# A change to a kernel

A Trainium2 kernel in raw Bass. Each change is traced through the code before it is run; then its result is given, and at the end why.

## The inputs

From the reference program:

~~~python
kernel_name = 'mk_xattn_seq_d2_seqx_r4_4d7997'
~~~

The reference program's inputs, by name, type and shape:

~~~text
x: float32 [64, 128, 256]
ctx_1024: float32 [64, 128, 256]
L0_xattn_ln_q_g: float32 [256]
L0_xattn_ln_q_b: float32 [256]
L0_xattn_ln_k_g: float32 [256]
L0_xattn_ln_k_b: float32 [256]
L0_xattn_ln_v_g: float32 [256]
L0_xattn_ln_v_b: float32 [256]
L0_xattn_Wq: float32 [16, 64, 256]
L0_xattn_Wk: float32 [16, 64, 256]
L0_xattn_Wv: float32 [16, 64, 256]
L0_xattn_fc_w: float32 [256, 1024]
L0_xattn_fc_b: float32 [256]
L0_xattn_rel_bias: float32 [1023]
L0_xattn_ln2_g: float32 [256]
L0_xattn_ln2_b: float32 [256]
L0_xattn_W1: float32 [1024, 256]
L0_xattn_b1: float32 [1024]
L0_xattn_W2: float32 [256, 1024]
L0_xattn_b2: float32 [256]
L1_xattn_Wq: float32 [256, 256]
L1_xattn_bq: float32 [256]
L1_xattn_Wk: float32 [256, 16]
L1_xattn_bk: float32 [16]
L1_xattn_Wv: float32 [256, 16]
L1_xattn_bv: float32 [16]
L1_xattn_Wo: float32 [256, 256]
L1_xattn_bo: float32 [256]
L1_xattn_Wg: float32 [512, 256]
L1_xattn_bg: float32 [256]
L1_xattn_rms_w: float32 [256]
~~~

## The kernel

This version passes the check below. Parts that the changes do not touch are left out, as marked.

~~~python
from contextlib import ExitStack
import numpy as np
import concourse.bass as bass
from concourse import mybir
F32 = mybir.dt.float32
F32R = mybir.dt.float32r
ALU = mybir.AluOpType
ACT = mybir.ActivationFunctionType
P = 128
HI, LO = 0, 1
BANKS, BANK = 8, 512
class Bank:
    tile, giver = None, None
    def __getitem__(self, key):
        return self.tile[key]
    def give(self, token):
        self.giver = token
class Step:
    def __init__(self, engine, name, value, by, work, after, place):
        self.engine, self.name, self.value, self.by, self.work = engine, name, value, by, work
        self.after, self.place = after, place
class Steps:
    ENGINES = ("sync", "tensor", "vector", "scalar", "gpsimd")
    TABLE = {"gelu": "gelu", "exps0": "exp", "exps1": "exp", "tanh": "exp"}
    LENGTH = dict(
        x_turned=0.43, c_turned=0.43, rawc_turned=0.43, h_turned=0.43, x2_turned=0.43, proj_qk=1.31, proj_v=1.31,
        proj_kv1=1.2, proj_q1=1.75, scores=1.0, scores1=0.45, probs0_turned=0.43, probs1_turned=0.43, pv=1.0,
        pv1=1.0, fc=1.35, w1=1.35, w2=1.45, out_mm=2.6, center=0.43,
score_max0=0.85, score_max1=0.85, neg_max0=0.08, neg_max1=0.08, sum_inv0=0.1, sum_inv1=0.1, k_out=0.8, v_out=0.6, probs0_out_v=0.6, probs1_out_v=0.6, o_lo=0.6, x_lo=0.6, c_lo=0.6, h_lo=0.6,
        hid_hi=0.6, hid_lo=1.15, o1_out=0.33, k1_out=0.25, ag=0.6, gate=0.15, x_hat=0.4, x1=0.6, x2=0.6,
        ln0_stats=0.6, ln2_stats=0.3, x_norm=0.33, c_norm=0.33, h_norm=0.33, kblock_lo=1.05, q1_lo=1.6,
# ... lines 32 to 38 stand in the diff
    ISSUE = 0.1
    def __init__(self, nc, ctx, tiles):
        self.nc, self.ctx, self.tiles = nc, ctx, tiles
        self.sem, self.count, self.engine_of = {}, {}, {}
        self.steps = []
        self.queue = {e: [] for e in self.ENGINES}
        self.place = 0.0
    def step(self, engine, name, work, after=(), by=1):
        if name not in self.sem:
            self.sem[name] = self.ctx.enter_context(self.nc.semaphore(name))
            self.count[name], self.engine_of[name] = 0, engine
        assert self.engine_of[name] == engine
        self.count[name] += by
        after = [token for token in after if token is not None]
        self.steps.append(Step(engine, name, self.count[name], by, work, after, self.place))
        return name, self.count[name]
    def order(self):
# ... lines 56 to 63 left out
        free = [(0.0, i, None) for i in range(len(self.tiles))]
# ... lines 65 to 78 left out
        while left:
# ... lines 80 to 100 left out
            for t in s.after:
                if not isinstance(t, Bank):
                    waits.append(t)
                elif t.tile is None:
# ... lines 105 to 107 left out
                    if last_reader is not None:
                        waits.append(last_reader)
            if token in freed_by:
                free.append((ends[token] + self.HANDOVER, freed_by[token].index, token))
            self.queue[s.engine].append((s, waits))
        self.clock = clock
    def load(self, name, work, after=()):
        return self.step("sync", name, work, after, by=16)
    def replay(self, engine, eng):
        passed = {}
        for s, waits in self.queue[engine]:
            for name, value in waits:
                if passed.get(name, 0) < value:
                    passed[name] = value
                    eng.wait_ge(self.sem[name], value)
            s.work(eng).then_inc(self.sem[s.name], s.by)
def two_block_xattn(nc, t):
    NBATCH, SEQ, D = t["x"].shape
    GROUP = 2
    NG = NBATCH // GROUP
    KD = D // P
    TOK = GROUP * SEQ
    F = t["wq_t"].shape[1]
    H0 = 16
    HS = F // H0
    NC_F = F // P
    QUAD = BANK // SEQ
    NQ = H0 // QUAD
    QC = QUAD * HS // P
    QW = QUAD * HS
    H1 = 16
    HD = D // H1
    HPC = P // HD
# ... lines 141 to 147 left out
    with ExitStack() as ctx:
        S = Steps(nc, ctx, [ctx.enter_context(nc.psum_tensor(f"bank{i}", [P, BANK], F32)) for i in range(BANKS)])
        step, load = S.step, S.load
        def sb(name, shape, dt=F32):
            return ctx.enter_context(nc.sbuf_tensor(name, shape, dt))
        wq = sb("wq", [P, 2, KD, F], F32R)
        wk = sb("wk", [P, 2, KD, F], F32R)
        wv = sb("wv", [P, 2, KD, F], F32R)
        wfc = sb("wfc", [P, 2, NC_F, D], F32R)
# ... lines 157 to 168 stand in the diff
        winb = sb("winb", [P, SEQ])
        block_of = sb("block_of", [P, HPC])
        head_of = sb("head_of", [P, QUAD])
        ones = sb("ones", [P, P])
        half_exp = sb("half_exp", [P, 4])
# ... lines 174 to 188 stand in the diff
        normed = sb("normed", [P, NT, D])
        stats = sb("stats", [P, 4, 6])
        moments = sb("moments", [P, 4, 2])
        rstd = sb("rstd", [P, 4])
        stats2 = sb("stats2", [P, GROUP, 6])
        moments2 = sb("moments2", [P, GROUP, 2])
        rstd2 = sb("rstd2", [P, GROUP])
        xT = sb("xT", [P, 2, KD, TOK], F32R)
        cT = sb("cT", [P, 2, KD, TOK], F32R)
        hT = sb("hT", [P, 2, KD, TOK], F32R)
        rawcT = sb("rawcT", [P, KD, TOK])
# ... lines 200 to 203 left out
        NS = 4
        soft = sb("soft", [P, NS, QUAD, SEQ])
        softT = sb("softT", [P, NS, QUAD, SEQ])
# ... lines 207 to 211 left out
        HH = NC_F // 2
        hid = sb("hid", [P, HH, TOK])
        hidS = sb("hidS", [P, 2, HH, TOK], F32R)
        x2T = sb("x2T", [P, KD, TOK])
        UW = QUAD * HD
# ... lines 217 to 229 left out
        sumsq = sb("sumsq", [P, 1])
        rrms = sb("rrms", [P, 1])
        def f32(ap):
            return ap.bitcast(F32)
        def mm3(pe, out, stat, mov, first, last, **kw):
# ... lines 235 to 263 stand in the diff
            pool.memset(ident[:], 0.0)
            pool.memset(center[:], -1.0 / SEQ)
            pool.memset(winb[:], 0.0)
            pool.memset(block_of[:], 1.0)
            return pool.memset(vpad[:], 0.0)
        filled = step("gpsimd", "filled", pool_consts)
        def pool_select(pool):
# ... lines 271 to 276 left out
            return pool.affine_select(out=block_of[:], in_=block_of[:], compare_op=ALU.is_ge, fill=0.0, base=0,
                                      pattern=[[-HD, HPC]], channel_multiplier=1)
        selected = step("gpsimd", "selected", pool_select, [filled])
        def pool_select2(pool):
            pool.affine_select(out=winb[:], in_=winb[:], compare_op=ALU.is_ge, fill=MASKED,
                               base=WINDOW_HALF, pattern=[[-1, SEQ]], channel_multiplier=1)
            return pool.affine_select(out=block_of[:], in_=block_of[:], compare_op=ALU.is_ge, fill=0.0,
                                      base=HD - 1, pattern=[[HD, HPC]], channel_multiplier=-1)
# ... lines 285 to 344 stand in the diff
        col_read = [None, None]
# ... lines 346 to 364 stand in the diff
                for k in range(KD):
# ... lines 366 to 372 stand in the diff
        bank = Bank()
# ... lines 374 to 395 stand in the diff
                for i, src in enumerate(sources):
                    last = v.bn_stats(st[:, i, :], src)
                return last
            a = step("vector", f"{tag}_stats", bn, after)
            def aggregate(v):
# ... lines 401 to 430 left out
        def fetch(g):
            s = g % 2
            done["x", (g,)] = load(f"load_x{s}", lambda sp: sp.dma_start(
                X[:, s, :, :], t["x"][g * GROUP:(g + 1) * GROUP].rearrange("b t d -> t b d")), [of("x1", g - 2)])
            done["c", (g,)] = load("load_c", lambda sp: sp.dma_start(
                C[:], t["ctx"][g * GROUP:(g + 1) * GROUP].rearrange("b t d -> t b d")),
                [of("c_norm", g - 1), of("rawc_turned", g - 1)])
        def front_stats(g):
            s = g % 2
            done["ln", (g,)] = layernorm_stats(
                "ln0", [X[:, s, b, :] for b in range(GROUP)] + [C[:, b, :] for b in range(GROUP)],
                stats, moments, rstd, [of("x", g), of("c", g), of("x_norm", g - 1), of("c_norm", g - 1)])
        def front_norm(g, which):
            name = "xc"[which]
            pieces, tokens = [], []
            for b in range(GROUP):
                src = X[:, g % 2, b, :] if which == 0 else C[:, b, :]
                slot, token = normalise(name, src, moments, rstd, which * GROUP + b, [of("ln", g)])
                pieces.append(slot)
                tokens.append(token)
            done[name + "_norm", (g,)] = tokens[-1]
            state[name, g] = pieces
        def front_turn(g, which):
            name, dst = "xc"[which], (xT, cT)[which]
            pieces = state.pop((name, g))
            bank, turned = to_feature_major(name, [normed[:, s, :] for s in pieces], [of(name + "_norm", g)])
# ... lines 457 to 459 left out
            lo = split_out(name, bank, lambda part: dst[:, part, :, :].rearrange("p k n -> p (k n)"), turned, readers)
            done[name + "T", (g,)] = lo
        def turn_raw(g):
            bank, turned = to_feature_major("rawc", [C[:, b, :] for b in range(GROUP)], [of("c", g)])
            done["rawc_turned", (g,)] = turned
            done["raw", (g,)] = step("scalar", "rawc_copy", lambda a: a.copy(
                rawcT[:].rearrange("p k n -> p (k n)"), bank[:]),
                                     [turned, of("proj_kv1", g - 1)])
            bank.give(done["raw", (g,)])
        def proj_kv1(g):
# ... lines 470 to 482 stand in the diff
            done["v1", (g,)] = step("vector", "k1_out", lambda v: v.tensor_tensor(
                v1[:, g % NK1, :, :], bank[:, TOK:TOK + GROUP * HD].rearrange("p (b e) -> p b e", b=GROUP),
                bv1[:].unsqueeze(1).broadcast_to([P, GROUP, HD]), ALU.add), [of("vpad", g - NK1, GROUP - 1)])
            bank.give(done["v1", (g,)])
        def proj_qk(g, Q):
            s = Q % 2
            for w, src, dst, bias, name in ((wq, xT, qT, bq, "q"), (wk, cT, kT, bk, "k")):
                bank = Bank()
                def mms(pe, w=w, src=src, bank=bank):
                    for c in range(QC):
                        cols = slice((Q * QC + c) * P, (Q * QC + c + 1) * P)
                        for k in range(KD):
# ... lines 495 to 501 stand in the diff
                        for c in range(QC):
                            i = Q * QC + c
# ... lines 504 to 510 stand in the diff
                            i = Q * QC + c
# ... lines 512 to 518 stand in the diff
        def prev_quad(g, Q):
            n = g * NQ + Q - 2
            return n // NQ, n % NQ
        def last_unit(g, Q):
            return g, 2 * Q + 1
        def proj_v(g, Q):
            s = Q % 2
            bank = Bank()
            def mms(pe):
                for b in range(GROUP):
                    for k in range(KD):
# ... lines 530 to 536 stand in the diff
        def biased_max(bank, bias_tile, scale, scored, slot):
            def add_max(v):
                for h in range(QUAD):
# ... lines 540 to 546 stand in the diff
        def exponentials(key):
            slot, scale, m = state[key]
            def exps(a):
                for h in range(QUAD):
                    last = a.activation(soft[:, slot, h, :], soft[:, slot, h, :], ACT.Exp,
                                        bias=neg_max[:, slot, h:h + 1], scale=scale,
                                        accum_out=row_sum[:, slot, h:h + 1])
                return last
            state[key] = (slot, step("scalar", "exps" + key[0][1], exps, [m]))
        def divide(key):
            slot, e = state[key]
            r = step("vector", "sum_inv" + key[0][1], lambda v: v.reciprocal(inv_sum[:, slot, :], row_sum[:, slot, :]), [e])
            state[key] = (slot, step("gpsimd", "norm_" + key[0], lambda p: p.tensor_tensor(
                soft[:, slot, :, :], soft[:, slot, :, :],
                inv_sum[:, slot, :].unsqueeze(2).broadcast_to([P, QUAD, SEQ]), ALU.mult), [e, r]))
        def turn_probs(block, slot, normed_token, on_scalar):
            bank = Bank()
            def transposes(pe):
                for h in range(QUAD):
# ... lines 566 to 577 stand in the diff
        def tiles(m):
            return m // 2, m % 2 * HS, [(c, b) for c in range(QC) for b in range(GROUP)]
        def scores(g, m):
            Q, r, which = tiles(m)
            s = Q % 2
            bank = Bank()
            def mms(pe):
                for h, (c, b) in enumerate(which):
# ... lines 586 to 588 left out
            mm = done["scores", (g, m)] = step("tensor", "scores", mms, [of("q", g, Q), of("k", g, Q), bank])
# ... lines 590 to 594 left out
        def pv0(g, Q):
            s = Q % 2
            bank = Bank()
            units = [(slot, token, r) for slot, token, r in
                     (state.pop(("a0", g, m)) + (tiles(m)[1],) for m in (2 * Q, 2 * Q + 1))]
            def mms(pe):
                for h, (c, b) in enumerate(tiles(2 * Q)[2]):
                    col = (b * QC + c) * SEQ
                    for slot, _, r in units:
                        last = pe.matmul(bank[r:r + HS, col:col + SEQ], V[:, s, b, c * P + r:c * P + r + HS],
                                         softT[:, slot, h, :], start=True, stop=True)
# ... lines 606 to 612 stand in the diff
            if Q == 0:
                state["fc"] = Bank()
            bank = state["fc"]
            token = state["oT"]
            def mms(pe):
                for b in range(GROUP):
                    for c in range(QC):
                        last = mm3(pe, bank[:, b * D:(b + 1) * D], lambda part: OT[:, part, b, c, :],
# ... lines 621 to 627 stand in the diff
            bank = state["fc"]
            xb = step("gpsimd", "x_plus_fcb", lambda p: p.tensor_tensor(
                X[:, s, :, :], X[:, s, :, :], fcb[:].unsqueeze(1).broadcast_to([P, GROUP, D]), ALU.add),
# ... lines 631 to 637 stand in the diff
            for b in range(GROUP):
                slot, token = normalise("h", xs[:, b, :], moments2, rstd2, b, [rs])
                pieces.append(slot)
                tokens.append(token)
            done["x1b", (g,)] = step("gpsimd", "x1_plus_b2", lambda p: p.tensor_tensor(
                xs, xs, b2[:].unsqueeze(1).broadcast_to([P, GROUP, D]), ALU.add), [tokens[-1], consts])
            state["h", g] = (pieces, tokens)
        def turn_h(g):
            pieces, tokens = state.pop(("h", g))
            bank, turned = to_feature_major("h", [normed[:, s, :] for s in pieces], tokens)
            for s in pieces:
                scratch_free[s] = turned
            lo = split_out("h", bank, lambda part: hT[:, part, :, :].rearrange("p k n -> p (k n)"), turned, [of("w1", g - 1, 1)])
            done["hT", (g,)] = lo
        def mlp_in(g, half, pair):
            bank = Bank()
            first = half * HH + pair * 2
            def mms(pe):
                for c in range(2):
                    for k in range(KD):
                        last = mm3(pe, bank[:, c * TOK:(c + 1) * TOK],
# ... lines 659 to 671 stand in the diff
            flat = hid[:].rearrange("p c n -> p (c n)")
            act = step("scalar", "gelu", lambda a: a.activation(flat, flat, ACT.Gelu), [state["hid"]])
            hi = step("vector", "hid_hi", lambda v: v.tensor_copy(
                hidS[:, HI, :, :].rearrange("p c n -> p (c n)"), flat), [act, state.get("w2_read")])
            lo = step("vector", "hid_lo", lambda v: v.tensor_tensor(
                hidS[:, LO, :, :].rearrange("p c n -> p (c n)"), flat,
                f32(hidS[:, HI, :, :]).rearrange("p c n -> p (c n)"), ALU.subtract), [hi, act])
            state["hid_read"] = lo
            state["hidS"] = lo
        def mlp_out(g, half, b):
            if half == 0 and b == 0:
                state["w2"] = Bank()
            bank = state["w2"]
            def mms(pe):
                for c in range(HH):
                    last = mm3(pe, bank[:, b * D:(b + 1) * D], lambda part: hidS[:, part, c, b * SEQ:(b + 1) * SEQ],
# ... lines 688 to 694 stand in the diff
            x2 = done["x2", (g,)] = step("vector", "x2", lambda v: v.tensor_tensor(flat, bank[:], flat, ALU.add),
                                         [state["w2_read"], of("x1b", g)])
            bank.give(x2)
        def turn_x2(g):
            bank, turned = to_feature_major("x2", [x1[:, g % 2, b, :] for b in range(GROUP)], [of("x2", g)])
            token = done["x2T", (g,)] = step("scalar", "x2_out", lambda a: a.copy(
                x2T[:].rearrange("p k n -> p (k n)"), bank[:]),
                                             [turned, of("out_mm", g - 1, GROUP - 1)])
            bank.give(token)
        def proj_q1(g):
            bank = Bank()
            def mms(pe):
# ... lines 707 to 711 left out
            mm = step("tensor", "proj_q1", mms, [of("x2T", g), bank, consts])
            halves = [(u, u // 2, slice(u % 2 * UW, u % 2 * UW + UW), slice((1 - u % 2) * UW, (2 - u % 2) * UW))
                      for u in range(NU1)]
            free = of("scores1", g - 1, GROUP - 1, NU1 - 1)
            def hi(a):
# ... lines 717 to 747 left out
        def scores1(g, b, u):
            bank = Bank()
            rows, cols = slice(u % 2 * UW, u % 2 * UW + UW), slice(b * SEQ, (b + 1) * SEQ)
            def mms(pe):
                pe.matmul(bank[:], qS[rows, u, cols], kblock[rows, LO, :, :], start=True, stop=False)
                return pe.matmul(bank[:], qS[:, u, cols], kblock[:, HI, :, :], start=False, stop=True)
            mm = done["scores1", (g, b, u)] = step("tensor", "scores1", mms, [of("q1", g), of("kblock", g, b), bank])
# ... lines 755 to 759 left out
        def pv1(g, b, c):
            if c == 0:
                state["o1"] = Bank()
            bank = state["o1"]
            units = [(slot, token, i * UW) for i, (slot, token) in
                     enumerate(state.pop(("a1", g, b, 2 * c + i)) for i in range(2))]
            def mms(pe):
                for h in range(QUAD):
                    for slot, _, r in units:
                        last = pe.matmul(bank[r:r + UW, c * SEQ:(c + 1) * SEQ], vpad[:, h * UW:(h + 1) * UW],
                                         softT[:, slot, h, :], start=(h == 0), stop=(h == QUAD - 1))
                return last
# ... lines 772 to 778 stand in the diff
                    o1T[:].rearrange("p c n -> p (c n)"), bank[:, 0:KD * SEQ]), [mm, of("out_mm", pg, pb)])
                bank.give(token)
        def out_mm(g, b):
            bank = Bank()
            def mms(pe):
                pe.matmul(bank[:], o1T[:, 0, :], wog[:, 0, :], start=True, stop=False)
                for k in range(KD):
# ... lines 786 to 792 stand in the diff
            bank.give(a0)
            th = step("scalar", "tanh", lambda a: a.activation(gate[:], ag[:, D:2 * D], ACT.Tanh, scale=0.5),
                      [a0, of("mix1", pg, pb)])
            df = step("gpsimd", "mix", lambda p: p.tensor_tensor(ag[:, 0:D], ag[:, 0:D], x1[:, g % 2, b, :], ALU.subtract),
                      [a0, of("mix2", pg, pb)])
            g1 = step("vector", "gate", lambda v: v.tensor_scalar(gate[:], gate[:], 0.5, 0.5, ALU.mult, ALU.add), [th])
            g2 = step("gpsimd", "mix", lambda p: p.tensor_tensor(gate[:], gate[:], ag[:, D:2 * D], ALU.mult), [g1])
            m1 = done["mix1", (g, b)] = step("gpsimd", "mix", lambda p: p.tensor_tensor(
                ag[:, 0:D], ag[:, 0:D], gate[:], ALU.mult), [g2, df])
# ... lines 802 to 825 left out
        work = []
        def spread(start, span, pieces):
            work.extend((start + i * span / len(pieces), piece) for i, piece in enumerate(pieces))
# ... lines 829 to 874 left out
        def block1_pieces(g):
            pieces = [lambda: (spread_k(g, 0), spread_v(g, 0)), lambda: turn_x2(g), lambda: proj_q1(g)]
            units = [(b, u) for b in range(GROUP) for u in range(NU1)]
            for n in range(len(units) + 4):
                if n < len(units):
# ... lines 880 to 882 left out
                    if u == NU1 - 1 and b + 1 < GROUP:
                        pieces.append(lambda b=b: spread_k(g, b + 1))
                if n % 2 == 1 and 0 <= n - 3 < len(units):
                    b, u = units[n - 3]
                    pieces.append(lambda b=b, u=u: pv1(g, b, u // 2))
                    if u // 2 == KD - 1 and b + 1 < GROUP:
                        pieces.append(lambda b=b: spread_v(g, b + 1))
                if 1 <= n and n - 1 < len(units):
                    b, u = units[n - 1]
                    pieces.append(lambda b=b, u=u: turn1(g, b, u))
                if 4 <= n and units[n - 4][1] == NU1 - 1:
# ... lines 894 to 900 stand in the diff
            spread(n, 1.0, attention_pieces(n))
        for g in range(NG):
            start = (g + 1) * UNITS + 3.0
            spread(start, MLP_SPAN, mlp_pieces(g))
            spread(start + MLP_SPAN, BLOCK1_SPAN, block1_pieces(g))
        for S.place, piece in sorted(work, key=lambda w: w[0]):
            piece()
        S.order()
        name, value = done["stored", (NBATCH - 1,)]
        fin = [(S.sem[name], value)]
        block = ctx.enter_context(nc.Block())
        @block.sync
        def _(eng):
            S.replay("sync", eng)
            for sem, value in fin:
                eng.wait_ge(sem, value)
        @block.tensor
        def _(eng):
            S.replay("tensor", eng)
        @block.vector
        def _(eng):
            S.replay("vector", eng)
        @block.scalar
        def _(eng):
            S.replay("scalar", eng)
        @block.gpsimd
        def _(eng):
            S.replay("gpsimd", eng)
def kernel(x, ctx_1024, **w):
    import concourse.bacc as bacc
    from concourse.bass_utils import run_bass_kernel_spmd
    D = x.shape[2]
    T = x.shape[1]
    a = {k.replace("L0_xattn_", "0").replace("L1_xattn_", "1"): v for k, v in w.items()}
    rel = a["0rel_bias"]
# ... lines 936 to 951 stand in the diff
    for name, v in arrays.items():
        v = np.ascontiguousarray(v)
        ins[f"in_{name}"] = v
        tensors[name] = nc.dram_tensor(f"in_{name}", v.shape, mybir.dt.from_np(v.dtype), kind="ExternalInput").ap()
    tensors["out"] = nc.dram_tensor("out_0", x.shape, F32, kind="ExternalOutput").ap()
# ... lines 957 to 959 left out
~~~

## The check

Each version is built for the chip and then run in the instruction-level simulator with its race detector on. The run must end, and the outputs must be finite and agree with the reference within bounds. A version can fail by a data race, a semaphore race, a deadlock, NaN or inf, wrong values, a read of memory that it has not written, or a refusal by the build. The simulator fills memory that was never written with NaN and refuses most reads of bytes that still belong to an earlier tile.

## Change 1, to the kernel above

~~~diff
--- before.py
+++ after.py
@@ -32,7 +32,8 @@
         exps0=1.7, exps1=1.7, q_out=0.72, probs0_out_s=0.48, probs1_out_s=0.48, o_hi=0.48, x_hi=0.48, c_hi=0.48, h_hi=0.48, hid_out=0.72, gelu=2.25,
         q1_out=1.43, x2_out=0.48, rawc_copy=0.48, tanh=0.31, square=0.4, y_out=0.26,
         norm_a0=1.0, norm_a1=1.0, kblock=1.0, vpad=0.33, mix=0.69, rrms=0.46, ln0_rstd=0.96, ln2_rstd=0.63,
-        x_plus_fcb=1.23, x1_plus_b2=1.23, load_x0=2.5, load_x1=2.5, load_c=2.5, store=2.5)
+        x_plus_fcb=1.23, x1_plus_b2=1.23, raw0=5.0, raw1=5.0, raw2=5.0, raw3=5.0, raw4=5.0, consts=14.0, cols_in=2.2, bias_mm=3.3, folded=0.85, wo_wg=0.85, bcol_made=0.2, bias=0.1, filled=1.6, selected=1.0,
+        w_hi=1.0, w_lo=1.2, load_x0=2.5, load_x1=2.5, load_c=2.5, store=2.5)
     TABLE_LOAD = 1.3
     HANDOVER = 0.15
     PATIENCE = 0.1
@@ -157,12 +158,19 @@
         w1 = sb("w1", [P, 2, KD, F], F32R)
         w2 = sb("w2", [P, 2, NC_F, D], F32R)
         wq1 = sb("wq1", [P, KD, D])
-        wkv1 = sb("wkv1", [P, 2, KD, HD])
-        wk1 = sb("wk1", [P, KD, P])
+        wkv1 = sb("wkv1", [P, KD, P + HD])
         wog = sb("wog", [P, KD, 2 * D])
         wgx = sb("wgx", [P, KD, D])
-        gains = sb("gains", [P, 3 + 1, KD])
-        shifts = sb("shifts", [P, 3 + 1, KD])
+        NORMS = 4
+        cols = sb("cols", [P, t["cols"].shape[1]])
+        at = iter(np.cumsum([0] + 2 * NORMS * [KD] + [NC_F, KD, KD, 1]).tolist())
+        first = [next(at) for _ in range(2 * NORMS + 5)]
+        gains = [cols[:, first[i]:first[i + 1]] for i in range(NORMS)]
+        shifts = [cols[:, first[NORMS + i]:first[NORMS + i + 1]] for i in range(NORMS)]
+        b1, bq1, bo_col, bk1 = (cols[:, first[2 * NORMS + i]:first[2 * NORMS + i + 1]] for i in range(4))
+        rows = sb("rows", [P, 5 * D + HD])
+        fcb, b2, bog, rmsw, bv1 = (rows[:, i:j] for i, j in (
+            (0, D), (D, 2 * D), (2 * D, 4 * D), (4 * D, 5 * D), (5 * D, 5 * D + HD)))
         ident = sb("ident", [P, P])
         center = sb("center", [P, P])
         relb = sb("relb", [P, SEQ])
@@ -174,15 +182,6 @@
         bq = sb("bq", [P, NC_F])
         bk = sb("bk", [P, NC_F])
         bv = sb("bv", [P, NC_F])
-        b1 = sb("b1", [P, NC_F])
-        bq1 = sb("bq1", [P, KD])
-        bk1 = sb("bk1", [P, 1])
-        bo_col = sb("bo_col", [P, KD])
-        fcb = sb("fcb", [P, D])
-        b2 = sb("b2", [P, D])
-        bog = sb("bog", [P, 2 * D])
-        bv1 = sb("bv1", [P, HD])
-        rmsw = sb("rmsw", [P, D])
         X = sb("X", [P, 2, GROUP, D])
         C = sb("C", [P, GROUP, D])
         NT = 4
@@ -235,29 +234,18 @@
             pe.matmul(out, stat(LO), mov(HI), start=first, stop=False, **kw)
             pe.matmul(out, stat(HI), mov(LO), start=False, stop=False, **kw)
             return pe.matmul(out, stat(HI), mov(HI), start=False, stop=last, **kw)
-        def bcast(ap):
-            return ap.partition_broadcast(P)
-        small = []
-        for i, n in enumerate(("ln_q", "ln_k", "ln_v", "ln2")):
-            small.append((gains[:, i, :], t[n + "_g"]))
-            small.append((shifts[:, i, :], t[n + "_b"]))
-        small += [(relb[:], t["rel"]), (fcb[:], bcast(t["fc_b"])), (b2[:], bcast(t["b2"])),
-                  (b1[:], t["b1"]), (bq1[:], t["bq1"]), (bo_col[:], t["bo_col"]),
-                  (bog[:, 0:D], bcast(t["bo"])), (bog[:, D:2 * D], bcast(t["bg"])),
-                  (bv1[:], bcast(t["bv1"])), (rmsw[:], bcast(t["rms_w"])),
-                  (wq1[:], t["wq1"].rearrange("(k p) n -> p k n", p=P)),
-                  (wkv1[:, 0, :, :], t["wk1"].rearrange("(k p) n -> p k n", p=P)),
-                  (wkv1[:, 1, :, :], t["wv1"].rearrange("(k p) n -> p k n", p=P)),
-                  (wog[:, :, 0:D], t["wo"].rearrange("(k p) n -> p k n", p=P)),
-                  (wgx[:], t["wg"][D:2 * D, :].rearrange("(k p) n -> p k n", p=P))]
-        small += [(bk1[HD * j:HD * (j + 1), :], t["bk1"].rearrange("(p o) -> p o", o=1)) for j in range(HPC)]
-        def load_small(sp):
-            for dst, src in small[:-1]:
-                sp.dma_start(dst, src).then_inc(S.sem["consts"], 16)
-            return sp.dma_start(*small[-1])
-        S.sem["consts"] = ctx.enter_context(nc.semaphore("consts"))
-        S.count["consts"], S.engine_of["consts"] = 16 * (len(small) - 1), "sync"
-        consts = load("consts", load_small)
+        LOADS, SETUP = -90.0, -80.0
+        S.place = -100.0
+        cols_in = load("cols_in", lambda sp: sp.dma_start(cols[:], t["cols"]))
+        def by_chunk(ap):
+            return ap.rearrange("(k p) n -> p k n", p=P)
+        consts = None
+        for dst, src in ((relb[:], t["rel"]), (rows[:], t["rows"].partition_broadcast(P)),
+                         (wkv1[:], by_chunk(t["wkv1"])), (wq1[:], by_chunk(t["wq1"])),
+                         (wog[:, :, 0:D], by_chunk(t["wo"])), (wgx[:], by_chunk(t["wg"][D:2 * D, :]))):
+            S.place = LOADS + 1.0
+            consts = load("consts", lambda sp, dst=dst, src=src: sp.dma_start(dst, src))
+        S.place = SETUP
         def pool_consts(pool):
             pool.memset(half_exp[:], -0.5)
             pool.memset(ones[:], 1.0)
@@ -285,60 +273,63 @@
         masks = step("gpsimd", "selected", pool_select2, [selected])
         heads_made = step("gpsimd", "selected", lambda p: p.tensor_tensor(
             head_of[:], block_of[:, 0:QUAD], block_of[:, QUAD:2 * QUAD], ALU.add), [masks])
-        stage = [hid[:].rearrange("p a b -> p (a b)"), softT[:, 0:2, :, :].rearrange("p i j n -> p (i j n)")]
-        stage_free = [None, None]
-        HALF = KD * F // 2
-        bias_done = {}
-        def prepare(n, name, src, dst, gain, bias_cols):
-            slot = prepare.count % 2
-            prepare.count += 1
+        stage = [buf.rearrange("p i n -> p (i n)") for buf in (
+            soft[:, 0:2, :, :].rearrange("p s i n -> p (s i) n"), softT[:, 0:2, :, :].rearrange("p s i n -> p (s i) n"),
+            hid[:], softT[:, 2:4, :, :].rearrange("p s i n -> p (s i) n"),
+            soft[:, 2:4, :, :].rearrange("p s i n -> p (s i) n"))]
+        SOFT0, SOFTT0, HID, SOFTT1, SOFT1 = range(5)
+        stage_free, stage_used = [None] * 5, [None] * 5
+        bias_done, split = {}, {}
+        def prepare(name, slot, src, dst, gain=None, shift=None, out_bank=None, n=0):
             buf = stage[slot]
+            use, S.place = S.place, LOADS
             raw = load(f"raw{slot}", lambda sp: sp.dma_start(
                 buf if len(src.shape) == 2 else buf.rearrange("p (c n) -> p c n", c=src.shape[1]), src),
-                [stage_free[slot]])
-            used = None
-            if bias_cols is not None:
-                shift, out_bank = bias_cols
+                [stage_free[slot], stage_used[slot]])
+            used, S.place = None, use
+            if gain is None:
+                hi = step("scalar", "w_hi", lambda a: a.copy(dst(HI), buf), [raw])
+                lo = step("vector", "w_lo", lambda v: v.tensor_tensor(
+                    dst(LO), buf, f32(dst(HI)), ALU.subtract), [raw, hi])
+            else:
                 def bias_mm(pe):
                     for c in range(NC_F):
-                        last = pe.matmul(out_bank[:, c:c + 1], buf[:, c * P:(c + 1) * P], shifts[:, shift, n:n + 1],
+                        last = pe.matmul(out_bank[:, c:c + 1], buf[:, c * P:(c + 1) * P], shift,
                                          start=(n == 0 and c == 0), stop=(n == KD - 1), skip_group_check=True)
                     return last
-                used = step("tensor", "bias_mm", bias_mm, [raw, consts, out_bank])
-                bias_done[name] = used
-            ready = raw
-            if gain is not None:
-                ready = step("vector", "scaled", lambda v: v.tensor_scalar(
-                    buf, buf, gains[:, gain, n:n + 1], None, ALU.mult), [raw, consts, used])
-            hi = step("scalar", "w_hi", lambda a: a.copy(dst(HI), buf), [ready])
-            lo = step("vector", "w_lo", lambda v: v.tensor_tensor(dst(LO), buf, f32(dst(HI)), ALU.subtract),
-                      [ready, hi])
-            stage_free[slot] = lo
-            return lo
-        prepare.count = 0
-        def half_k(w):
-            return lambda n: (lambda part: w[:, part, n, :])
-        def half_c(w):
+                used = bias_done[name] = step("tensor", "bias_mm", bias_mm, [raw, cols_in, out_bank])
+                hi = step("scalar", "w_hi", lambda a: a.activation(
+                    dst(HI), buf, ACT.Identity, scale=gain), [raw, cols_in])
+                lo = step("vector", "w_lo", lambda v: v.scalar_tensor_tensor(
+                    dst(LO), buf, gain, f32(dst(HI)), ALU.mult, ALU.subtract), [raw, cols_in, hi])
+            stage_free[slot], stage_used[slot] = lo, used
+            split[name] = lo
+        def from_norm(name, i, w, src, bias, slots):
+            bank = Bank()
+            for n in range(KD):
+                prepare(name, slots[n], t[src][n * P:(n + 1) * P, :], lambda part, n=n: w[:, part, n, :],
+                        gains[i][:, n:n + 1], shifts[i][:, n:n + 1], bank, n)
+            if name == "w1":
+                made = step("vector", "bias", lambda v: v.tensor_tensor(
+                    bias[:], bank[:, 0:NC_F], bias[:], ALU.add), [bias_done[name], cols_in])
+            else:
+                made = step("vector", "bias", lambda v: v.tensor_copy(bias[:], bank[:, 0:NC_F]), [bias_done[name]])
+            bank.give(made)
+            bias_done[name] = made
+        def plain(name, w, src, slots):
             half = NC_F // 2
-            return lambda n: (lambda part: w[:, part, n * half:(n + 1) * half, :].rearrange("p c n -> p (c n)"))
-        for name, w, idx, src, bias in (("q", wq, 0, "wq_t", bq), ("k", wk, 1, "wk_t", bk), ("v", wv, 2, "wv_t", bv),
-                                        ("1", w1, 3, "w1_t", b1)):
-            bank = Bank()
-            for n in range(KD):
-                prepare(n, name, t[src][n * P:(n + 1) * P, :], half_k(w)(n), idx, (idx, bank))
-            if name == "1":
-                done = step("vector", "bias", lambda v, bank=bank: v.tensor_tensor(
-                    b1[:], bank[:, 0:NC_F], b1[:], ALU.add), [bias_done[name], consts])
-            else:
-                done = step("vector", "bias", lambda v, bank=bank, bias=bias: v.tensor_copy(
-                    bias[:], bank[:, 0:NC_F]), [bias_done[name]])
-            bank.give(done)
-            bias_done[name] = done
-        for w, src in ((wfc, "fc_t"), (w2, "w2_t")):
             for n in range(2):
-                rows = F // 2
-                weights = prepare(n, src, t[src][n * rows:(n + 1) * rows, :].rearrange("(c p) n -> p c n", p=P),
-                                  half_c(w)(n), None, None)
+                prepare(name, slots[n], t[src][n * half * P:(n + 1) * half * P, :].rearrange("(c p) n -> p c n", p=P),
+                        lambda part, n=n: w[:, part, n * half:(n + 1) * half, :].rearrange("p c n -> p (c n)"))
+        from_norm("wq", 0, wq, "wq_t", bq, (SOFT0, SOFTT0))
+        from_norm("wk", 1, wk, "wk_t", bk, (HID, SOFTT1))
+        from_norm("wv", 2, wv, "wv_t", bv, (SOFT1, SOFT0))
+        LOADS, S.place = LOADS + 2.0, 0.5
+        plain("wfc", wfc, "fc_t", (SOFTT0, HID))
+        S.place = 6.0
+        from_norm("w1", 3, w1, "w1_t", b1, (SOFTT1, SOFT1))
+        plain("w2", w2, "w2_t", (HID, SOFTT1))
+        S.place = 4.0
         bcol = x1[:, 0, :, 0:P]
         bank = Bank()
         token = None
@@ -346,19 +337,20 @@
         for c in range(NC_F):
             made = step("vector", "bcol_made", lambda v, c=c: v.tensor_scalar(
                 bcol[:, c % 2, :], ones[:], bv[:, c:c + 1], None, ALU.mult),
-                [filled, bias_done["v"], col_read[c % 2]])
+                [filled, bias_done["wv"], col_read[c % 2]])
             def fold(pe, c=c, bank=bank):
                 pe.matmul(bank[:, 0:D], bcol[:, c % 2, :], f32(wfc[:, HI, c, :]), start=(c == 0), stop=False)
                 return pe.matmul(bank[:, 0:D], bcol[:, c % 2, :], f32(wfc[:, LO, c, :]), start=False,
                                  stop=(c == NC_F - 1))
-            col_read[c % 2] = token = step("tensor", "bias_mm", fold, [made, weights, bank])
+            col_read[c % 2] = token = step("tensor", "folded", fold, [made, split["wfc"], bank])
         fcb_ready = step("vector", "bias", lambda v, bank=bank: v.tensor_tensor(
             fcb[:], bank[:, 0:D], fcb[:], ALU.add), [token, consts])
         bank.give(fcb_ready)
-        wo_t, wga = stage[0][:, 0:KD * D], stage[1][:, 0:KD * D]
-        got = [load(f"raw{i}", lambda sp, dst=dst, src=src: sp.dma_start(
-            dst.rearrange("p (k n) -> p k n", k=KD), src.rearrange("(k p) n -> p k n", p=P)), [stage_free[i]])
-            for i, (dst, src) in enumerate(((wo_t, t["wo_t"]), (wga, t["wg"][0:D, :])))]
+        S.place = 7.0
+        wo_t, wga = stage[SOFT1][:, 0:KD * D], stage[SOFT1][:, KD * D:2 * KD * D]
+        got = [load(f"raw{SOFT1}", lambda sp, dst=dst, src=src: sp.dma_start(
+            dst.rearrange("p (k n) -> p k n", k=KD), by_chunk(src)), [stage_free[SOFT1], stage_used[SOFT1]])
+            for dst, src in ((wo_t, t["wo_t"]), (wga, t["wg"][0:D, :]))][-1:]
         for i in range(KD):
             bank = Bank()
             def wo_wg(pe, i=i, bank=bank):
@@ -366,7 +358,7 @@
                     last = pe.matmul(bank[:, 0:D], wo_t[:, k * D + i * P:k * D + (i + 1) * P],
                                      wga[:, k * D:(k + 1) * D], start=(k == 0), stop=(k == KD - 1))
                 return last
-            token = step("tensor", "bias_mm", wo_wg, got + [bank])
+            token = step("tensor", "wo_wg", wo_wg, got + [bank])
             done = step("vector", "bias", lambda v, i=i, bank=bank: v.tensor_copy(
                 wog[:, i, D:2 * D], bank[:, 0:D]), [token])
             bank.give(done)
@@ -374,22 +366,21 @@
         for k in range(KD):
             made = step("vector", "bcol_made", lambda v, k=k: v.tensor_scalar(
                 bcol[:, k % 2, :], ones[:], bo_col[:, k:k + 1], None, ALU.mult), [col_read[k % 2], consts])
-            token = step("tensor", "bias_mm", lambda pe, k=k, bank=bank: pe.matmul(
+            token = step("tensor", "folded", lambda pe, k=k, bank=bank: pe.matmul(
                 bank[:, 0:D], bcol[:, k % 2, :], wga[:, k * D:(k + 1) * D], start=(k == 0), stop=(k == KD - 1)),
                 [made, bank] + got)
         ready = step("vector", "bias", lambda v, bank=bank: v.tensor_tensor(
             bog[:, D:2 * D], bank[:, 0:D], bog[:, D:2 * D], ALU.add), [token, consts])
+        wog_ready = done
         bank.give(ready)
-        hid_free, softT_read = token, token
-        setup = step("vector", "bias", lambda v: v.tensor_copy(
-            wk1[:].rearrange("p k (j e) -> p k j e", j=HPC),
-            wkv1[:, 0, :, :].unsqueeze(2).broadcast_to([P, KD, HPC, HD])), [consts])
+        stage_free[SOFT1], stage_used[SOFT1] = token, None
         done = {}
         def of(stage, *index):
             return None if index[0] < 0 else done[stage, index]
         scratch_free = [None] * NT
         scratch_at = [0]
-        soft_free, softT_free = [None] * NS, [softT_read] * NS
+        soft_free = [[stage_free[i], stage_used[i]] for i in (SOFT0, SOFT0, SOFT1, SOFT1)]
+        softT_free = [[stage_free[i], stage_used[i]] for i in (SOFTT0, SOFTT0, SOFTT1, SOFTT1)]
         def layernorm_stats(tag, sources, st, mo, rs, after):
             n = len(sources)
             def bn(v):
@@ -470,13 +461,13 @@
             bank = Bank()
             def proj(pe):
                 for k in range(KD):
-                    pe.matmul(bank[:, 0:TOK], wk1[:, k, :], rawcT[:, k, :], start=(k == 0), stop=(k == KD - 1))
+                    pe.matmul(bank[:, 0:TOK], wkv1[:, k, 0:P], rawcT[:, k, :], start=(k == 0), stop=(k == KD - 1))
                 for b in range(GROUP):
                     for k in range(KD):
                         last = pe.matmul(bank[:, TOK + b * HD:TOK + (b + 1) * HD], rawcT[:, k, b * SEQ:(b + 1) * SEQ],
-                                         wkv1[:, 1, k, :], start=(k == 0), stop=(k == KD - 1))
-                return last
-            mm = done["proj_kv1", (g,)] = step("tensor", "proj_kv1", proj, [of("raw", g), bank, setup, consts])
+                                         wkv1[:, k, P:P + HD], start=(k == 0), stop=(k == KD - 1))
+                return last
+            mm = done["proj_kv1", (g,)] = step("tensor", "proj_kv1", proj, [of("raw", g), bank, consts])
             step("vector", "k1_out", lambda v: v.tensor_scalar(
                 k1T[:, g % NK1, :], bank[:, 0:TOK], bk1[:, 0:1], None, ALU.add),
                 [mm, of("kblock", g - NK1, GROUP - 1)])
@@ -495,7 +486,7 @@
                             last = mm3(pe, bank[:, c * TOK:(c + 1) * TOK], lambda part: w[:, part, k, cols],
                                        lambda part: src[:, part, k, :], k == 0, k == KD - 1)
                     return last
-                mm = step("tensor", "proj_qk", mms, [of("xT", g), of("cT", g), bank, weights])
+                mm = step("tensor", "proj_qk", mms, [of("xT", g), of("cT", g), bank, split["wq"], split["wk"]])
                 free = of("scores", *last_unit(*prev_quad(g, Q)))
                 if name == "q":
                     def out(a, bank=bank):
@@ -504,7 +495,7 @@
                             last = a.activation(qT[:, s, c, :], bank[:, c * TOK:(c + 1) * TOK], ACT.Identity,
                                                 bias=bq[:, i:i + 1])
                         return last
-                    token = step("scalar", "q_out", out, [mm, free, bias_done["q"]])
+                    token = step("scalar", "q_out", out, [mm, free, bias_done["wq"]])
                 else:
                     def out(v, bank=bank):
                         for c in range(QC):
@@ -512,7 +503,7 @@
                             last = v.tensor_scalar(kT[:, s, c, :], bank[:, c * TOK:(c + 1) * TOK], bk[:, i:i + 1],
                                                    None, ALU.add)
                         return last
-                    token = step("vector", "k_out", out, [mm, free])
+                    token = step("vector", "k_out", out, [mm, free, bias_done["wk"]])
                 bank.give(token)
                 done[name, (g, Q)] = token
             done["proj_qk", (g, Q)] = mm
@@ -530,7 +521,7 @@
                         last = mm3(pe, bank[:, b * QW:(b + 1) * QW], lambda part: cT[:, part, k, b * SEQ:(b + 1) * SEQ],
                                    lambda part: wv[:, part, k, Q * QW:(Q + 1) * QW], k == 0, k == KD - 1)
                 return last
-            mm = done["proj_v", (g, Q)] = step("tensor", "proj_v", mms, [of("cT", g), bank, weights])
+            mm = done["proj_v", (g, Q)] = step("tensor", "proj_v", mms, [of("cT", g), bank, split["wv"]])
             token = done["v", (g, Q)] = step("vector", "v_out", lambda v: v.tensor_copy(
                 V[:, s, :, :].rearrange("p b n -> p (b n)"), bank[:]), [mm, of("pv", *prev_quad(g, Q))])
             bank.give(token)
@@ -540,7 +531,7 @@
                     last = v.tensor_tensor_reduce(soft[:, slot, h, :], bank[:, h * SEQ:(h + 1) * SEQ], bias_tile[:],
                                                   1.0, LOWEST, ALU.add, ALU.max, row_max[:, slot, h:h + 1])
                 return last
-            m = step("vector", f"score_max{slot // 2}", add_max, [scored, soft_free[slot], consts, masks])
+            m = step("vector", f"score_max{slot // 2}", add_max, [scored, *soft_free[slot], consts, masks])
             bank.give(m)
             return step("vector", f"neg_max{slot // 2}", lambda v: v.tensor_scalar(
                 neg_max[:, slot, :], row_max[:, slot, :], -scale, None, ALU.mult), [m])
@@ -566,12 +557,12 @@
                     last = pe.transpose(bank[:, h * SEQ:(h + 1) * SEQ], soft[:, slot, h, :], ident[:])
                 return last
             turned = step("tensor", f"probs{block}_turned", transposes, [normed_token, bank])
-            soft_free[slot] = turned
+            soft_free[slot] = [turned]
             dst = softT[:, slot, :, :].rearrange("p h n -> p (h n)")
             if on_scalar:
-                token = step("scalar", f"probs{block}_out_s", lambda a: a.copy(dst, bank[:]), [turned, softT_free[slot]])
+                token = step("scalar", f"probs{block}_out_s", lambda a: a.copy(dst, bank[:]), [turned, *softT_free[slot]])
             else:
-                token = step("vector", f"probs{block}_out_v", lambda v: v.tensor_copy(dst, bank[:]), [turned, softT_free[slot]])
+                token = step("vector", f"probs{block}_out_v", lambda v: v.tensor_copy(dst, bank[:]), [turned, *softT_free[slot]])
             bank.give(token)
             return token
         state = {}
@@ -606,7 +597,7 @@
                 return last
             mm = done["pv", (g, Q)] = step("tensor", "pv", mms, [units[0][1], units[1][1], of("v", g, Q), bank])
             for slot, _, _ in units:
-                softT_free[slot] = mm
+                softT_free[slot] = [mm]
             dst = lambda part: OT[:, part, :, :, :].rearrange("p b c n -> p (b c n)")
             state["oT"] = split_out("o", bank, dst, mm, [state.get("fc_read")])
         def fc(g, Q):
@@ -621,7 +612,7 @@
                                    lambda part: wfc[:, part, Q * QC + c, :], Q == 0 and b == 0 and c == 0,
                                    Q == NQ - 1 and c == QC - 1, skip_group_check=True)
                 return last
-            state["fc_read"] = step("tensor", "fc", mms, [token, bank, weights])
+            state["fc_read"] = step("tensor", "fc", mms, [token, bank, split["wfc"]])
         def finish_attention(g):
             s = g % 2
             xs = x1[:, s, :, :]
@@ -631,7 +622,7 @@
                 [of("x", g), of("x_norm", g), fcb_ready])
             x1_done = done["x1", (g,)] = step("vector", "x1", lambda v: v.tensor_tensor(
                 xs.rearrange("p b d -> p (b d)"), bank[:], X[:, s, :, :].rearrange("p b d -> p (b d)"), ALU.add),
-                [state["fc_read"], xb, of("x1_read", g - 2)])
+                [state["fc_read"], xb, of("x1_read", g - 2), ready])
             bank.give(x1_done)
             rs = layernorm_stats("ln2", [xs[:, b, :] for b in range(GROUP)], stats2, moments2, rstd2, [x1_done])
             pieces, tokens = [], []
@@ -659,13 +650,13 @@
                                    lambda part: w1[:, part, k, (first + c) * P:(first + c + 1) * P],
                                    lambda part: hT[:, part, k, :], k == 0, k == KD - 1)
                 return last
-            mm = done["w1", (g, half)] = step("tensor", "w1", mms, [of("hT", g), bank, weights])
+            mm = done["w1", (g, half)] = step("tensor", "w1", mms, [of("hT", g), bank, split["w1"]])
             def out(a):
                 for c in range(2):
                     last = a.activation(hid[:, pair * 2 + c, :], bank[:, c * TOK:(c + 1) * TOK], ACT.Identity,
                                         bias=b1[:, first + c:first + c + 1])
                 return last
-            token = step("scalar", "hid_out", out, [mm, state.get("hid_read", hid_free), bias_done["1"]])
+            token = step("scalar", "hid_out", out, [mm, state.get("hid_read", stage_free[HID]), bias_done["w1"]])
             bank.give(token)
             state["hid"] = token
         def gelu(g, half):
@@ -688,7 +679,7 @@
                                lambda part: w2[:, part, half * HH + c, :], half == 0 and b == 0 and c == 0,
                                half == 1 and c == HH - 1, skip_group_check=True)
                 return last
-            state["w2_read"] = step("tensor", "w2", mms, [state["hidS"], bank, weights])
+            state["w2_read"] = step("tensor", "w2", mms, [state["hidS"], bank, split["w2"]])
         def block1_in(g):
             bank = state["w2"]
             flat = x1[:, g % 2, :, :].rearrange("p b d -> p (b d)")
@@ -772,7 +763,7 @@
             mm = done["pv1", (g, b, c)] = step("tensor", "pv1", mms,
                                                [units[0][1], units[1][1], of("vpad", g, b), bank])
             for slot, _, _ in units:
-                softT_free[slot] = mm
+                softT_free[slot] = [mm]
             if c == KD - 1:
                 pg, pb = before(g, b)
                 token = done["o1", (g, b)] = step("vector", "o1_out", lambda v: v.tensor_copy(
@@ -786,7 +777,7 @@
                     pe.matmul(bank[:, D:2 * D], x2T[:, k, b * SEQ:(b + 1) * SEQ], wgx[:, k, :],
                               start=False, stop=False, skip_group_check=True)
                 return pe.matmul(bank[:], o1T[:, 1, :], wog[:, 1, :], start=False, stop=True)
-            mm = done["out_mm", (g, b)] = step("tensor", "out_mm", mms, [of("o1", g, b), of("x2T", g), bank, setup])
+            mm = done["out_mm", (g, b)] = step("tensor", "out_mm", mms, [of("o1", g, b), of("x2T", g), bank, wog_ready, consts])
             pg, pb = before(g, b)
             a0 = step("vector", "ag", lambda v: v.tensor_tensor(ag[:], bank[:], bog[:], ALU.add),
                       [mm, of("mix1", pg, pb), ready])
@@ -894,7 +885,8 @@
                     b = units[n - 4][0]
                     pieces.append(lambda b=b: (out_mm(g, b), center_out(g, b)))
             return pieces
-        spread(-1.0, 1.0, [lambda: fetch(0), lambda: front_stats(0), lambda: front_norm(0, 0),
+        work.append((-95.0, lambda: fetch(0)))
+        spread(SETUP, 1.0, [lambda: front_stats(0), lambda: front_norm(0, 0),
                            lambda: front_norm(0, 1), lambda: front_turn(0, 0), lambda: front_turn(0, 1),
                            lambda: proj_qk(0, 0), lambda: proj_v(0, 0)])
         for n in range(NG * UNITS + 4):
@@ -936,16 +928,18 @@
     ntok = (rel.shape[0] + 1) // 2
     def columns(v):
         return v.reshape(-1, P).T
+    norms = ("0ln_q", "0ln_k", "0ln_v", "0ln2")
+    heads_in_chunk = P // a["1Wk"].shape[1]
     arrays = {
         "x": x, "ctx": ctx_1024,
         "wq_t": a["0Wq"].reshape(-1, D).T, "wk_t": a["0Wk"].reshape(-1, D).T, "wv_t": a["0Wv"].reshape(-1, D).T,
         "fc_t": a["0fc_w"].T, "w1_t": a["0W1"].T, "w2_t": a["0W2"].T,
-        "ln_q_g": columns(a["0ln_q_g"]), "ln_q_b": columns(a["0ln_q_b"]), "ln_k_g": columns(a["0ln_k_g"]), "ln_k_b": columns(a["0ln_k_b"]),
-        "ln_v_g": columns(a["0ln_v_g"]), "ln_v_b": columns(a["0ln_v_b"]), "ln2_g": columns(a["0ln2_g"]), "ln2_b": columns(a["0ln2_b"]),
-        "fc_b": a["0fc_b"], "b1": columns(a["0b1"]), "b2": a["0b2"],
         "rel": np.stack([rel[r + ntok - T:r + ntok][::-1] for r in range(T)]),
-        "wq1": a["1Wq"], "wk1": a["1Wk"], "wv1": a["1Wv"], "bq1": columns(a["1bq"]), "bk1": a["1bk"], "bv1": a["1bv"],
-        "wo": a["1Wo"], "wo_t": a["1Wo"].T, "bo": a["1bo"], "bo_col": columns(a["1bo"]), "wg": a["1Wg"], "bg": a["1bg"], "rms_w": a["1rms_w"],
+        "cols": np.concatenate([columns(a[n + "_g"]) for n in norms] + [columns(a[n + "_b"]) for n in norms] + [
+            columns(a["0b1"]), columns(a["1bq"]), columns(a["1bo"]), columns(np.tile(a["1bk"], heads_in_chunk))], axis=1),
+        "rows": np.concatenate([a["0fc_b"], a["0b2"], a["1bo"], a["1bg"], a["1rms_w"], a["1bv"]]),
+        "wkv1": np.concatenate([np.tile(a["1Wk"], (1, heads_in_chunk)), a["1Wv"]], axis=1),
+        "wq1": a["1Wq"], "wo": a["1Wo"], "wo_t": a["1Wo"].T, "wg": a["1Wg"],
     }
     nc = bacc.Bacc("TRN2", target_bir_lowering=False, num_devices=1)
     ins, tensors = {}, {}
~~~

### Trace

1. Hunks in order.
 - LENGTH: durations added for the set-up step names.
 - Tiles: `wkv1` becomes [P, KD, P+HD]; `wk1` goes; `cols` and `rows` replace thirteen small tiles, and gains, shifts, b1, bq1, bo_col, bk1, fcb, b2, bog, rmsw, bv1 become slices.
 - Loads: one `cols_in` load and six `consts` loads.
 - Staging: five areas over soft, softT and hid, semaphores raw0..raw4, scaling moved into `w_hi`/`w_lo`.
 - Folding: renamed "folded" and "wo_wg"; wo_t and wga both in SOFT1.
 - `soft_free`/`softT_free` become lists; `weights` waits become `split[...]`; x1 waits `ready`; out_mm waits `wog_ready, consts`.
 - First-group work moves to place -80, its fetch to -95. Host arrays are concatenated.

2. Shapes. The staging and halves fit F=1024, D=256, SEQ=128, so KD=2, NC_F=8, QUAD=4, TOK=256, HD=16, HPC=8. The cumsum list has 1+8+4 = 13 entries and `first` takes 2*4+5 = 13. Gains sit at 0..8, shifts at 8..16, b1 at 16:24, bq1 at 24:26, bo_col at 26:28, bk1 at 28:29. The host concatenates four `_g`, four `_b`, then 0b1, 1bq, 1bo and tiled 1bk: 29 columns, the same order.

3. Rows: fcb 0:256, b2 256:512, bog 512:1024, rmsw 1024:1280, bv1 1280:1296. The host order is fc_b, b2, bo, bg, rms_w, bv. The old bog was bo then bg, so this matches. `wkv1` has the tiled Wk in 0:128 and Wv in 128:144; column j*16+e holds Wk[:, e], as the removed broadcast copy made it. The tiled bk1 repeats 16 values 8 times over partitions, as the removed loop of loads did.

4. Does any staging area overlap another live one? Each soft half is 2*4*128 = 1024 fp32, and hid is 4*256 = 1024. Norm weights need F=1024 and plain halves 4*256=1024. wo_t takes 0:512 and wga 512:1024 of SOFT1. The five areas are distinct bytes.

5. Slot reuse. SOFT0: wq n=0, wv n=1. SOFTT0: wq n=1, wfc n=0. HID: wk n=0, wfc n=1, w2 n=0. SOFTT1: wk n=1, w1 n=0, w2 n=1. SOFT1: wv n=0, w1 n=1, wo_t/wga. Each reload waits `[stage_free[slot], stage_used[slot]]`, that is `w_lo` and, after a norm weight, `bias_mm`. Is the ScalarE reader covered? `w_lo` waits hi, so yes. All readers finish before the overwrite.

6. DMA semaphores. The Trainium skill's DMA page warns that two DMAs in flight on one semaphore can meet an intermediate wait. `consts` has six loads in flight, but the surviving token is the last one, 96, which needs every increment. raw4 counts 16, 32, 48, 64; `[-1:]` keeps 64, covering both wo_t and wga, and nobody waits for 48. The wait for 32 precedes both, since they wait for w1's split. Closed.

7. Weight values. hi = Identity(buf*gain) rounded to the F32R tile; lo = buf*gain - hi through `scalar_tensor_tensor`. The buffer is no longer scaled in place, so the bias matmul reads raw weights concurrently without a hazard, and the formula W*shift is unchanged. A [P,1] scale pointer is legal on ScalarE and a [P,1] scalar on VectorE; both operands of the latter are SBUF fp32.

8. Bias PSUM. n=0,c=0 starts and clears the bank's bits; c=1..7 overwrite clear columns, then n=1 accumulates. Each weight has its own Bank, released after the bias copy. Both n steps use the name `bias_mm`, numbered by creation.

9. Are counts matched to issue order when places differ? The fcb "bias" step has place 4.0, but was created after w1's with 6.0, so its value is one higher. Whether order() keeps each name in sequence is in left-out lines. Printed code already relies on it for names such as "mix" and "bias", where one count spans several pieces. The renamed "folded" keeps the place-4 matmuls off the `bias_mm` counter. The printed lines show no failure.

10. Removed `weights` waits. proj_qk waits split wq and wk; their w_lo values also cover n=0. proj_v has wv, fc has wfc, the MLP has w1 and w2. The old k_out lacked a bias wait, and now has `bias_done["wk"]`; q_out has wq's; hid_out has w1's, whose add waits cols_in.

11. Who orders reads of `cols` that wait only for consts? bo_col in `bcol_made` and bk1 in `k1_out` are VectorE reads. Does VectorE meet cols_in first? `w_lo` waits cols_in, and `bcol_made` depends on bias_done wv or col_read, whose producers need cols_in transitively. For k1_out, the proj_kv1 chain does not itself include it; however w_lo at place -80 is on the same VectorE stream, and cols_in is the first load at -100, ahead of the consts loads. The stream wait closes this, given block 1 is placed later. bq1 is similar after w_hi on ScalarE.

12. Handover to the main loop. soft 0,1 wait wv n=1's w_lo and bias_mm. softT 0,1 wait wfc n=0; softT 2,3 wait w2 n=1. hid_out waits `stage_free[HID]`, w2 n=0's w_lo. soft 2,3 wait the last "folded" only. Could wo_wg still read SOFT1 if queued after folded? score_max1 also waits a scores1 matmul much later on TensorE, and the skill's TensorE page says matmuls complete in program order. Covered.

13. bcol lives in x1[:, 0]. The first x1 write has no earlier x1_read, but now waits `ready`, which waits the last folded matmul. Earlier bcol readers precede it on the same counter. wog's right half has wog_ready at i=1, covering i=0; its left half and wgx have consts; bog has `ready`.

14. Deadlock? Raw loads wait only for earlier splits; splits wait only for loads, cols_in and hi. x1 waits ready, which waits w1's split and consts; none waits for x1. Bank holders (fc, w1 bias, fold) are few against eight. No cycle appears. At -95, fetch(0) has only None predecessors.

15. Space: wk1+wkv1 was 256+64 floats, now 288; the rest shrinks or matches. Growth is nil.

16. Weighing: the riskiest new access is the reuse of x1[:, 0] as bcol after set-up is spread into the main loop, and `[..., of("x1_read", g - 2), ready]` closes it. The residual risk is name order and bank choice inside the left-out scheduler. The forecast is a pass.

Verdict before the run: it passes the check (chance of passing: 77 in 100).

### Result

The version passed the check.

## Why change 1 passed

A near version failed with a semaphore race:

~~~text
SemaphoreRace: PE (I-800) waits for semaphore $112 raw4 >= 48, which can be met by SP (I-92) (incremented it to 48) and also by SP (I-93) (incremented it to 64): on hardware the wait may pass after either.
~~~

From that version to this one:

~~~diff
--- before.py
+++ after.py
@@ -351,5 +351,5 @@
         got = [load(f"raw{SOFT1}", lambda sp, dst=dst, src=src: sp.dma_start(
             dst.rearrange("p (k n) -> p k n", k=KD), by_chunk(src)), [stage_free[SOFT1], stage_used[SOFT1]])
-            for dst, src in ((wo_t, t["wo_t"]), (wga, t["wg"][0:D, :]))]
+            for dst, src in ((wo_t, t["wo_t"]), (wga, t["wg"][0:D, :]))][-1:]
         for i in range(KD):
             bank = Bank()
~~~

Change 1 moves `wo_t` and `wga` into one area, `SOFT1`, so their two loads share semaphore `raw4`. Before the change they used `raw0` and `raw1`.

The `raw4` counts are 16 (wv, n=0), 32 (w1, n=1), 48 (`wo_t`) and 64 (`wga`). Both last loads wait for the same tokens, `[stage_free[SOFT1], stage_used[SOFT1]]`, and nothing orders one after the other.

The near version kept both tokens in `got`, so PE waited for `raw4 >= 48`. The message says that this wait can be met by I-92 or by I-93. The DMA page of the Trainium skill gives the rule: when two DMAs in flight share a semaphore, increments of the later can fill the count meant for the earlier.

`[-1:]` leaves only 64, the full total of all four loads. Reaching it needs every increment, so it proves that both halves have landed. It is the one token in `got`, and the `wo_wg` steps and the `folded` steps that read `wga` take it.

In the near version each of these steps also listed 64, so the work likely still started after both loads. That was not run on a chip.

The same total rule keeps `consts` right: its surviving token is 96, after six loads.

The trace in hindsight. The forecast was right, and step 6 decided it: "`[-1:]` keeps 64, covering both" is the line that the near version lacks. Step 16 named the `x1` reuse as the riskiest access instead.

Step 1 is false: "thirteen small tiles" are eleven, from `gains` to `rmsw`. Step 14 is false: "Raw loads wait only for earlier splits", yet they also wait `stage_used[slot]`, a `bias_mm` token after a norm weight.

Steps 9, 11 and 12 rested partly on the left-out scheduler lines and on unseen placement. The clean run settles their doubts for the simulator: name order, `k1_out` against `cols_in`, and `wo_wg` against the reuse of soft slots 2 and 3.

To carry over. When a change moves several DMA loads onto one semaphore, list every value that some step waits for: with loads unordered among themselves, only the total after the last of them is a sound wait.
